# Four-layer graph transformer with edge-derived attention bias and final graph aggregation

A Trainium2 kernel in raw Bass, and a series of changes to it. Each change is traced through the code, then its result is given.

The kernel runs four graph-transformer layers over 1250 nodes of width 512 and then one graph aggregation. Each engine has its own instruction stream inside one `nc.Block`, and semaphores order them; inside the `Fori` over `LAYERS` the counts in `S` keep rising and each wait on them adds `l * PER[name]`. Before the layers the noise input becomes the conditioning stack, and the edges are summed by one-hot matmuls into the two tables of `CW`, the first of which becomes the mask `L`. In a layer `pe` multiplies into PSUM banks, `act` and `dve` split the results into high and low parts, and the pool splits weights, computes reciprocal roots and normalises probabilities. SBUF tensors whose `ExitStack` has closed give their bytes to later tensors, and the same semaphores must order that reuse.

## The inputs

The reference program's inputs, by name, type and shape:

~~~text
x: float32 [1250, 512]
src: int32 [21250]
dst: int32 [21250]
edge_weight: float32 [21250]
node_vec1: float32 [1250, 1]
L0_gnn_f_w1: float32 [64, 16]
L0_gnn_f_b1: float32 [16]
L0_gnn_f_w2: float32 [16, 16]
L0_gnn_f_b2: float32 [16]
L0_gnn_s1_w: float32 [4, 16, 512]
L0_gnn_s1_b: float32 [4, 512]
L0_gnn_b1_w: float32 [4, 16, 512]
L0_gnn_b1_b: float32 [4, 512]
L0_gnn_wq: float32 [4, 512, 512]
L0_gnn_bq: float32 [4, 512]
L0_gnn_wk: float32 [4, 512, 512]
L0_gnn_bk: float32 [4, 512]
L0_gnn_wv: float32 [4, 512, 512]
L0_gnn_bv: float32 [4, 512]
L0_gnn_wo: float32 [4, 512, 512]
L0_gnn_bo: float32 [4, 512]
L0_gnn_s2_w: float32 [4, 16, 512]
L0_gnn_s2_b: float32 [4, 512]
L0_gnn_b2_w: float32 [4, 16, 512]
L0_gnn_b2_b: float32 [4, 512]
L0_gnn_m_w1: float32 [4, 512, 512]
L0_gnn_m_b1: float32 [4, 512]
L0_gnn_m_w2: float32 [4, 512, 512]
L0_gnn_m_b2: float32 [4, 512]
L1_gnn_weight: float32 [512, 512]
~~~

## The kernel

This version passes the check below. Parts that the changes do not touch are left out, as marked.

~~~python
from contextlib import ExitStack
import concourse.bass as bass
from concourse import mybir
ALU = mybir.AluOpType
ACT = mybir.ActivationFunctionType
AX = mybir.AxisListType
F32 = mybir.dt.float32
F32R = mybir.dt.float32r
BF16 = mybir.dt.bfloat16
F16 = mybir.dt.float16
I32 = mybir.dt.int32
P = 128
N = 1250
NT = -(-N // P)
NP = NT * P
LAST = N - (NT - 1) * P
D = 512
KT = D // P
H = 4
DH = D // H
LAYERS = 4
C16 = 16
FREQS = 32
EPS = 1e-5
SCALE = float(DH) ** -0.5
ABSENT = -1e30
E = 21250
GK = 3
GE = GK * P
NG = -(-E // GE)
WIN = 32
CHUNK_G = 7
NCH = NG // CHUNK_G
UNROLL_G = 2 * CHUNK_G
ET = NG * GK
FULL_G = E // GE
TAIL_E = E - FULL_G * GE
GROUPS = NT // 2
PAIR = 2 * P
KINDS = 7
SLOTS = 6
SROWS = C16 + 1
STACK = SLOTS * SROWS
BIAS_ROWS = 3 * LAYERS * KT
BIG = 3.0e38
COND_PART = (0, 0, 0, 1, 1, 2)
WEIGHT_PART = (0, 1, 2, 0, 1, 0)
TWO_PI = 6.283185307179586
TURN = (6.28125, 2029.0 / 2 ** 20, TWO_PI - 6.28125 - 2029.0 / 2 ** 20)
MAGIC = 1.5 * 2 ** 23
PI_IN = 3.1415925
WT_ROUNDS = ((0, 4), (4, 8), (8, NT))
ROUNDS = (
# ... lines 54 to 60 left out
PER = dict(
# ... lines 62 to 71 left out
    piece_hi=4 * H + 2 * KT, piece_split=4 * H + 2 * KT, pads_zero=3,
    chain=2 * 2 * NT + H * NT, bias_cur=1,
)
def build(nc, T, out):
    ctx = ExitStack()
    with ctx:
        def sb(name, shape, dt, c=ctx):
            return c.enter_context(nc.sbuf_tensor(name, shape, dt))
        def sem(name):
            return ctx.enter_context(nc.semaphore(name))
        w_dram = nc.dram_tensor("w_table", [NT, P, N], F32).ap()
        stack_dram = nc.dram_tensor("stacks", [STACK, KINDS, LAYERS, D], BF16).ap()
        ident = sb("ident", [P, P], F32)
        cstack = sb("cstack", [STACK, NP], BF16)
        stacks = sb("stacks_sb", [STACK, KINDS, D], BF16)
        bias_all = sb("bias_all", [P, 3, LAYERS, KT], F32)
        bias = sb("bias", [P, 3, KT], F32)
        half = sb("half", [P, 1], F32)
        bn = sb("bn", [P, 2, 6], F32)
        mv = sb("mv", [P, 4, 2], F32)
        rs = sb("rs", [P, 4], F32)
# ... lines 93 to 99 left out
        fcol = sb("fcol", [64, 3], F32)
        fcol_i = sb("fcol_i", [64, 1], I32)
        bias_rows = sb("bias_rows", [BIAS_ROWS, P], F32)
        oT_hi = sb("oT_hi", [P, PAIR], F32R)
        oT_lo = sb("oT_lo", [P, PAIR], F32R)
# ... lines 105 to 115 left out
        with ExitStack() as prep:
            with ExitStack() as late:
                cpart = [sb(f"cpart{i}", [33, NP], BF16, late) for i in range(3)]
            sin_a = sb("sin_a", [64, NP], F32, prep)
            sin_b = sb("sin_b", [64, NP], F32, prep)
            hcond = sb("hcond", [33, NP], F32, prep)
            cpart32 = sb("cpart32", [33, NP], F32, prep)
        x = sb("x", [P, NT, D], F32)
        with ExitStack() as fin:
            z_hi = sb("z_hi", [P, NT, D], F32R, fin)
            z_lo = sb("z_lo", [P, NT, D], F32R, fin)
        with ExitStack() as tables:
            CW = sb("CW", [P, 2, NT, N], F32, tables)
        L = sb("L", [P, NT, N], F32)
        yT_hi = sb("yT_hi", [P, KT, NP], F32R)
        yT_lo = sb("yT_lo", [P, KT, NP], F32R)
        with ExitStack() as mlp:
            hT_hi = sb("hT_hi", [P, 2, KT, PAIR], F32R, mlp)
# ... lines 134 to 136 left out
        with ExitStack() as fin:
            lw_raw = sb("lw_raw", [P, KT, D], F32, fin)
            x0 = sb("x0", [P, 2, D], F32, fin)
            res = sb("res", [P, 2, D], F32, fin)
        q_hi = sb("q_hi", [P, NP], F32R)
        q_lo = sb("q_lo", [P, NP], F32R)
        with ExitStack() as edges:
            eT = sb("eT", [P, 4, GK, NG], F32, edges)
            wres = sb("wres", [P, GK, NG], F32, edges)
            wpart = sb("wpart", [P, 3, NG, GK], BF16, edges)
            iota_h = sb("iota_h", [P, NP], F16, edges)
            grow = sb("grow", [1, 2, NG], F32, edges)
            grow_i = sb("grow_i", [1, NG + 1], I32, edges)
            viol = sb("viol", [1, 1], F32, edges)
            with ExitStack() as load:
                iota_i = sb("iota_i", [P, NP], I32, load)
                src_i = sb("src_i", [NG, GE], I32, load)
                dst_i = sb("dst_i", [NG, GE], I32, load)
# ... lines 155 to 159 left out
            win = sb("win", [P, 2, CHUNK_G * GK, 4, WIN], BF16, edges)
            onehot = sb("onehot", [P, 2, GK, NP], BF16, edges)
        with ExitStack() as tables:
            lnt = sb("lnt", [P, 2, N], F32, tables)
            absent = sb("absent", [P, 2, N], F32, tables)
        k_hi = sb("k_hi", [P, NP], F32R)
        k_lo = sb("k_lo", [P, NP], F32R)
        v_hi = sb("v_hi", [P, NT, DH], F32R)
        v_lo = sb("v_lo", [P, NT, DH], F32R)
# ... lines 169 to 172 left out
            y1 = sb("y1", [P, 2, D], F32, ln1)
        with ExitStack() as fin:
            WT_hi = sb("WT_hi", [P, 2, NT, P], F32R, fin)
            WT_lo = sb("WT_lo", [P, 2, NT, P], F32R, fin)
        PT_hi = sb("PT_hi", [P, NT, PAIR], F32R)
        PT_lo = sb("PT_lo", [P, NT, PAIR], F32R)
        prob = sb("prob", [P, 3, NP], F32)
        ps = ctx.enter_context(nc.psum_tensor("ps", [P, 8 * 512], F32))
        def bank(b, lo=0, hi=512):
            return ps[:, b * 512 + lo:b * 512 + hi]
        S = {name: sem(name) for name in PER}
        piece_in = [sem(f"piece_in{i}") for i in range(2)]
        stacks_in = sem("stacks_in")
        noise_in, f_in, bias_in, x_in, edge_in = (sem(n) for n in ("noise_in", "f_in", "bias_in", "x_in", "edge_in"))
        pre_set, kind_in, kind_free, kind_parts, kind_out = (sem(n) for n in ("pre_set", "kind_in", "kind_free", "kind_parts", "kind_out"))
        kchain, dchain, sin_ready, emb_ready, hraw, hexp, hsilu = (sem(n) for n in ("kchain", "dchain", "sin_ready", "emb_ready", "hraw", "hexp", "hsilu"))
        cond_raw, cond_hi, cond_parts, cstack_in, iota_set = (sem(n) for n in ("cond_raw", "cond_hi", "cond_parts", "cstack_in", "iota_set"))
        table_zero, edges_ready, edges_turned, eplan = (sem(n) for n in ("table_zero", "edges_ready", "edges_turned", "eplan"))
        e_win, e_parts, e_onehot, e_sum, e_added, e_chain = (sem(n) for n in ("e_win", "e_parts", "e_onehot", "e_sum", "e_added", "e_chain"))
        g_chain, g_onehot, g_sum, g_added = (sem(n) for n in ("g_chain", "g_onehot", "g_sum", "g_added"))
        tables_done, w_stored, mask_in, mask_ln, mask_done = (sem(n) for n in ("tables_done", "w_stored", "mask_in", "mask_ln", "mask_done"))
        x0_in = [sem(f"x0_in{i}") for i in range(2)]
        lw_in, lw_turned, lw_hi_done, lw_split = (sem(n) for n in ("lw_in", "lw_turned", "lw_hi_done", "lw_split"))
        fchain, fstats, frstd, x1_ready, x1_turned, x1_hi, x1_split = (sem(n) for n in ("fchain", "fstats", "frstd", "x1_ready", "x1_turned", "x1_hi", "x1_split"))
        fvar = sem("fvar")
        pool_passed, dve_passed = sem("pool_passed"), sem("dve_passed")
        z_ready, z_hi_done, z_split, pad_zero = (sem(n) for n in ("z_ready", "z_hi_done", "z_split", "pad_zero"))
        wt_in = [sem(f"wt_in{i}") for i in range(3)]
        wt_turned, wt_hi_done, wt_split, agg_ready, agg_added, res_ready = (sem(n) for n in ("wt_turned", "wt_hi_done", "wt_split", "agg_ready", "agg_added", "res_ready"))
        stored = [sem(f"stored{i}") for i in range(2)]
        def nt(t):
            return slice(t * P, (t + 1) * P)
        def pair(c):
            return slice(c * PAIR, (c + 1) * PAIR)
        NCHUNKS = ((0, 512), (512, 1024), (1024, NP))
        def round_view(PT, n, r):
            b = bank(5 + n % 2)
            if r == 2:
                return (PT[:, 8:10, :].rearrange("p d (j c) -> p j d c", j=2),
                        b.rearrange("p (j d c) -> p j d c", j=2, d=2))
            j, d = ROUNDS[r][0]
            return PT[:, d:d + 4, j * P:(j + 1) * P], b.rearrange("p (d c) -> p d c", d=4)
        def store(sp, j):
            n = P if j < NT - 1 else LAST
            sp.wait_ge(res_ready, j + 1)
            sp.dma_start(out[j * P:j * P + n, :], res[0:n, j % 2, :]).then_inc(stored[j % 2], 16)
        block = ctx.enter_context(nc.Block())
        @block.sync
        def _(sp):
            sp.wait_ge(pre_set, 1)
            sp.dma_start(sin_a[:, 0:N], T["node_vec1"].rearrange("n o -> o n").broadcast_to([64, N])).then_inc(noise_in, 16)
# ... lines 224 to 235 left out
            for i, name in enumerate(("L0_gnn_bq", "L0_gnn_bk", "L0_gnn_m_b1")):
                rows = slice(i * LAYERS * KT, (i + 1) * LAYERS * KT)
                sp.dma_start(bias_rows[rows, :], T[name].rearrange("l (t p) -> (l t) p", p=P)).then_inc(bias_in, 16)
            sp.wait_ge(cond_parts, 1)
            for i, part in enumerate(COND_PART):
                sp.dma_start(cstack[i * SROWS:i * SROWS + C16, :], cpart[part][0:C16, :]).then_inc(cstack_in, 16)
                sp.dma_start(cstack[i * SROWS + C16:(i + 1) * SROWS, :], cpart[part][32:33, :]).then_inc(cstack_in, 16)
            sp.wait_ge(pre_set, 5)
            sp.wait_ge(cstack_in, 16 * 2 * SLOTS)
            sp.dma_start(x[:, 0:NT - 1, :], T["x"][0:(NT - 1) * P, :].rearrange("(t p) d -> p t d", p=P)).then_inc(x_in, 16)
            sp.dma_start(x[0:LAST, NT - 1, :], T["x"][(NT - 1) * P:N, :]).then_inc(x_in, 16)
            sp.wait_ge(tables_done, 1)
            sp.dma_start(w_dram.rearrange("t p n -> p t n"), CW[:, 1]).then_inc(w_stored, 16)
# ... lines 249 to 267 left out
                        dst = piece[:, n % 2, :]
                    sp.dma_start(dst, src).then_inc(piece_in[n % 2], 16)
            sp.wait_ge(S["m2_ready"], LAYERS * NT)
            sp.dma_start(lw_raw[:], T["L1_gnn_weight"].rearrange("(t p) d -> p t d", p=P)).then_inc(lw_in, 16)
            def load_x0(t):
                n = P if t < NT - 1 else LAST
                if t >= 2:
                    sp.wait_ge(fstats, t - 1)
                sp.dma_start(x0[0:n, t % 2, :], T["x"][t * P:t * P + n, :]).then_inc(x0_in[t % 2], 16)
            for t in range(NT):
                load_x0(t)
            sp.wait_ge(pad_zero, 1)
            for j in range(NT):
                if j >= 3:
                    sp.wait_ge(wt_turned, 3 * (j - 2))
                sp.dma_start(prob[:, j % 3, 0:N], w_dram[j]).then_inc(wt_in[j % 3], 16)
                if j >= 3:
                    store(sp, j - 3)
            for j in range(NT - 3, NT):
                store(sp, j)
            for i in range(2):
                sp.wait_ge(stored[i], 16 * NT // 2)
        @block.gpsimd
        def _(pool):
            pool.memset(ident[:], 0.0).then_inc(iota_set, 1)
            pool.wait_ge(iota_set, 1)
            pool.iota(fcol_i[0:32, :], [[0, 1]], base=1, channel_multiplier=1).then_inc(iota_set, 1)
            pool.wait_ge(iota_set, 2)
            pool.iota(fcol_i[32:64, :], [[0, 1]], base=1, channel_multiplier=1).then_inc(iota_set, 1)
            pool.wait_ge(iota_set, 3)
            pool.iota(iota_i[:], [[1, NP]], base=0, channel_multiplier=0).then_inc(iota_set, 1)
            pool.affine_select(out=ident[:], in_=ident[:], pattern=[[-1, P]], compare_op=ALU.not_equal,
                               fill=1.0, base=0, channel_multiplier=1).then_inc(iota_set, 1)
            pool.memset(half[:], -0.5).then_inc(iota_set, 1)
            pool.memset(CW[:], 0.0).then_inc(table_zero, 1)
            pool.wait_ge(eplan, 2)
            flag = pool.value_load(grow_i[0:1, NG:NG + 1], min_val=0, max_val=1)
            with pool.If(flag < 1):
                with pool.Fori(0, NCH // 2) as i:
                    for c in range(2):
                        pool.wait_ge(e_win, i * 2 + c + 1)
                        pool.wait_ge(bias_in, 48)
                        for part in range(3):
                            oh = win[:, c, :, 0, :].rearrange("p (g b) w -> p g b w", b=GK)
                            o = win[:, c, :, 1 + part, :].rearrange("p (g b) w -> p g b w", b=GK)
                            wp = wpart[:, part, bass.ds(i * UNROLL_G + c * CHUNK_G, CHUNK_G), :]
                            m = pool.tensor_tensor(o, oh, wp.unsqueeze(3).to_broadcast([P, CHUNK_G, GK, WIN]), ALU.mult)
                        m.then_inc(e_parts, 1)
                pool.wait_ge(e_parts, NCH)
            for k in range(KINDS):
                pool.wait_ge(kind_in, 16 * (2 * min(k + 1, 4) + max(k - 3, 0)))
                one = 1.0 if k in (0, 2) else 0.0
                pool.tensor_scalar(raw17[32:33, :], raw17[32:33, :], one, None, ALU.add).then_inc(kchain, 1)
                for i in range(2):
                    pool.wait_ge(kchain, 5 * k + 2 * i + 2)
                    pool.tensor_tensor(raw17[:], raw17[:], part17[i][:], ALU.subtract).then_inc(kchain, 1)
                if k + 1 < KINDS:
                    pool.wait_ge(kind_parts, k + 1)
                    pool.memset(raw17[:], 0.0).then_inc(kind_free, 1)
            pool.wait_ge(tables_done, 1)
            for t in range(NT):
                if t >= 2:
                    pool.wait_ge(mask_done, t - 1)
                pool.tensor_scalar(lnt[:, t % 2, :], CW[:, 0, t, :], 0.5, None, ALU.max).then_inc(mask_in, 1)
                pool.tensor_scalar(absent[:, t % 2, :], CW[:, 0, t, :], 0.0, ABSENT, ALU.is_equal, ALU.mult).then_inc(mask_in, 1)
            with pool.Fori(0, LAYERS) as l:
                def at(name, n):
                    return l * PER[name] + n
                def wait(name, n):
                    pool.wait_ge(S[name], at(name, n))
                def settled():
                    pool.sem_inc(pool_passed, 1)
                def rsqrt(n):
                    i = n % 4
                    wait("stats_ready", n + 1)
                    settled()
                    pool.tensor_scalar(rs[:, i:i + 1], mv[:, i, 1:2], EPS, None, ALU.add).then_inc(S["var_eps"], 1)
                    wait("var_eps", n + 1)
                    pool.tensor_tensor(rs[:, i:i + 1], rs[:, i:i + 1], half[:], ALU.pow).then_inc(S["rstd_ready"], 1)
                def split(n, hi, lo, shape=lambda ap: ap):
                    pool.wait_ge(piece_in[n % 2], l * 8 * PER["piece_split"] + 16 * (n // 2 + 1))
                    settled()
                    raw = shape(piece[:, n % 2, :])
                    pool.tensor_copy(hi, raw).then_inc(S["piece_hi"], 1)
                    wait("piece_hi", n + 1)
                    pool.tensor_tensor(lo, raw, hi.bitcast(F32), ALU.subtract).then_inc(S["piece_split"], 1)
                def split_qkv(h, what):
                    if h:
                        wait(("qk_ready", "qk_ready", "v_ready")[what], GROUPS * h)
                    split(4 * h + what, wqkv_hi[:, what], wqkv_lo[:, what],
                          lambda ap: ap.rearrange("p (t n) -> p t n", t=KT))
                def split_wo(h):
                    if h:
                        wait("wo_ready", NT * h)
                    split(4 * h + 3, wo_hi[:], wo_lo[:])
                def split_mlp(which, t):
                    split(4 * H + KT * which + t, mw_hi[:, which, t, :], mw_lo[:, which, t, :])
                def norm(i):
                    wait("recip_ready", i + 1)
                    settled()
                    buf, r = prob[:, i % 3, 0:N], rnorm[:, i % 4:i % 4 + 1]
                    pool.tensor_scalar(buf, buf, r, 1.0, ALU.mult, ALU.mult).then_inc(S["probs_ready"], 1)
                def h_split(c, half_):
                    n = 2 * c + half_
                    wait("h_relu", n + 1)
                    if c >= 2:
                        wait("m2_ready", 2 * (c - 1))
                    settled()
                    hi = hT_hi[:, c % 2, 2 * half_:2 * half_ + 2, :]
                    lo = hT_lo[:, c % 2, 2 * half_:2 * half_ + 2, :]
                    pool.tensor_copy(hi, h32[:, half_]).then_inc(S["h_hi"], 1)
                    wait("h_hi", n + 1)
                    pool.tensor_tensor(lo, h32[:, half_], hi.bitcast(F32), ALU.subtract).then_inc(S["h_split"], 1)
                wait("m2_ready", 0)
                settled()
                pool.tensor_copy(bias[:], bias_all[:, :, bass.ds(l, 1), :].rearrange("p k o t -> p k (o t)")).then_inc(S["bias_cur"], 1)
                rsqrt(0)
                for what in range(2):
                    split_qkv(0, what)
                rsqrt(1)
                split_qkv(0, 2)
                rsqrt(2)
                split_wo(0)
                for t in range(3, NT):
                    rsqrt(t)
                for b in range(3):
                    pool.memset(prob[:, b, N:NP], 0.0).then_inc(S["pads_zero"], 1)
                norm(0)
                norm(1)
                for h in range(H):
                    for g in range(GROUPS):
                        if g < GROUPS - 1:
                            norm(NT * h + 2 * g + 2)
                            norm(NT * h + 2 * g + 3)
                        if g < 3 and h < H - 1:
                            split_qkv(h + 1, g)
                    if h < H - 1:
                        norm(NT * (h + 1))
                        norm(NT * (h + 1) + 1)
                        split_wo(h + 1)
                rsqrt(NT)
                rsqrt(NT + 1)
                wait("o_ready", H * GROUPS)
                for t in range(KT):
                    split_mlp(0, t)
                for c in range(GROUPS):
                    if c < GROUPS - 1:
                        rsqrt(NT + 2 * c + 2)
                        rsqrt(NT + 2 * c + 3)
                    h_split(c, 0)
                    h_split(c, 1)
                    if c == 0:
                        for t in range(KT):
                            split_mlp(1, t)
            pool.wait_ge(S["m2_ready"], LAYERS * NT)
            pool.memset(prob[:, :, N:NP], 0.0).then_inc(pad_zero, 1)
            for n in range(2 * NT):
                i = n % 4
# ... lines 426 to 430 left out
        def _(act):
# ... lines 432 to 434 left out
            def kind_stack(k):
                w, b = names[k]
                act.wait_ge(kind_free, k + 1)
                if w:
                    act.dma_start(raw17[0:C16, :].rearrange("j (l d) -> j l d", l=LAYERS),
                                  T[w].rearrange("l j d -> j l d")).then_inc(kind_in, 16)
                act.dma_start(raw17[32:33, :], T[b].rearrange("(o l) d -> o (l d)", o=1)).then_inc(kind_in, 16)
            def kind_store(k):
                act.wait_ge(kind_parts, k + 1)
                for i, part in enumerate(WEIGHT_PART):
                    act.dma_start(stack_dram[i * SROWS:i * SROWS + C16, k].rearrange("j l d -> j (l d)"),
                                  part17[part][0:C16, :]).then_inc(kind_out, 16)
                    act.dma_start(stack_dram[i * SROWS + C16:(i + 1) * SROWS, k].rearrange("j l d -> j (l d)"),
                                  part17[part][32:33, :]).then_inc(kind_out, 16)
# ... lines 449 to 459 left out
            act.wait_ge(hsilu, 1)
            act.activation(cpart32[0:C16, :], ps[0:C16, 0:NP], ACT.Exp, bias=f_b1[:, 1:2], scale=-1.0).then_inc(hexp, 1)
            act.wait_ge(cond_raw, 1)
            act.wait_ge(hsilu, 2)
            act.activation(cpart[0][:], ps[0:33, 3 * 512:3 * 512 + NP], ACT.Copy).then_inc(cond_hi, 1)
            for k in range(KINDS):
                kind_split(k)
# ... lines 467 to 474 left out
                def wait(name, n):
                    act.wait_ge(S[name], l * PER[name] + n)
                def y_hi_(n):
                    t = n % NT
                    wait("y_turned", n + 1)
                    act.activation(yT_hi[:, :, nt(t)], bank(5 + n % 2).rearrange("p (k c) -> p k c", k=KT),
                                   ACT.Copy).then_inc(S["y_hi"], 1)
                def qk_hi_(h, c):
                    wait("qk_ready", GROUPS * h + c + 1)
                    b = 2 + c % 3
                    act.activation(q_hi[:, pair(c)], bank(b, 0, PAIR), ACT.Identity, bias=bias[:, 0, h:h + 1])
                    act.activation(k_hi[:, pair(c)], bank(b, PAIR, 512), ACT.Identity, bias=bias[:, 1, h:h + 1])\
                       .then_inc(S["qk_hi"], 1)
                def v_hi_(h, c):
                    wait("v_ready", GROUPS * h + c + 1)
                    act.activation(v_hi[:, 2 * c:2 * c + 2, :], bank(7, 0, PAIR).rearrange("p (t c) -> p t c", t=2),
                                   ACT.Copy).then_inc(S["v_hi"], 1)
                def exp(i):
                    wait("masked", i + 1)
                    buf = prob[:, i % 3, 0:N]
                    act.activation(buf, buf, ACT.Exp, bias=nmax[:, i % 4:i % 4 + 1], scale=-1.0,
                                   accum_out=rsum[:, i % 4:i % 4 + 1]).then_inc(S["exped"], 1)
# ... lines 497 to 503 left out
                def o_hi_(h, g):
                    wait("o_ready", GROUPS * h + g + 1)
                    wait("wo_ready", NT * h + 2 * g)
                    act.activation(oT_hi[:], bank(7, 0, PAIR), ACT.Copy).then_inc(S["o_hi"], 1)
# ... lines 508 to 593 left out
        def _(dve):
            dve.memset(sin_a[:, N:NP], 0.0).then_inc(pre_set, 1)
            dve.memset(f_w2[:], 0.0).then_inc(dchain, 1)
            dve.memset(raw17[:], 0.0).then_inc(kind_free, 1)
# ... lines 598 to 602 left out
            def link(m):
                link_n[0] += 1
                m.then_inc(dchain, 1)
                dve.wait_ge(dchain, link_n[0])
# ... lines 607 to 610 left out
            link(dve.memset(fcol[32:64, 2:3], TWO_PI / 4))
            dve.wait_ge(iota_set, 3)
            link(dve.tensor_scalar(fcol[:, 0:1], fcol_i[:], TWO_PI / 16.0, None, ALU.mult))
            dve.wait_ge(noise_in, 16)
            link(dve.tensor_scalar(sin_a[:], sin_a[:], fcol[:, 0:1], None, ALU.mult))
            link(dve.tensor_scalar(sin_b[:], sin_a[:], 1.0 / TWO_PI, None, ALU.mult))
            link(dve.tensor_scalar(sin_b[:], sin_b[:], fcol[:, 1:2], None, ALU.add))
            link(dve.tensor_scalar(sin_b[:], sin_b[:], MAGIC, None, ALU.add))
            link(dve.tensor_scalar(sin_b[:], sin_b[:], -MAGIC, None, ALU.add))
            for c in TURN:
                link(dve.scalar_tensor_tensor(out=sin_a[:], in0=sin_b[:], scalar=-c, in1=sin_a[:], op0=ALU.mult, op1=ALU.add))
            link(dve.tensor_scalar(sin_a[:], sin_a[:], fcol[:, 2:3], PI_IN, ALU.add, ALU.min))
            dve.tensor_scalar(sin_a[:], sin_a[:], -PI_IN, None, ALU.max).then_inc(sin_ready, 1)
            dve.wait_ge(edge_in, 16 * 7)
            dve.tensor_copy(ef[:, 0, :], src_i[:])
            link(dve.tensor_copy(ef[:, 2, :], dst_i[:]))
            link(dve.tensor_reduce(gcol[:, 0:1], ef[:, 2, :], AX.X, ALU.min))
            link(dve.tensor_scalar(gcol[:, 0:1], gcol[:, 0:1], float(N - WIN), None, ALU.min))
            link(dve.tensor_scalar(ef[:, 1, :], ef[:, 2, :], gcol[:, 0:1], None, ALU.subtract))
            dve.tensor_reduce(gcol[:, 1:2], ef[:, 1, :], AX.X, ALU.max).then_inc(edges_ready, 1)
            dve.wait_ge(f_in, 16 * 4)
            dve.tensor_scalar(f_b1[:, 1:2], f_b1[:, 0:1], -1.0, None, ALU.mult).then_inc(hsilu, 1)
            dve.wait_ge(hexp, 1)
            dve.tensor_scalar(sin_b[0:C16, :], ps[0:C16, 0:NP], f_b1[:, 0:1], None, ALU.add)
            link(dve.tensor_scalar(cpart32[0:C16, :], cpart32[0:C16, :], 1.0, None, ALU.add))
            link(dve.reciprocal(cpart32[0:C16, :], cpart32[0:C16, :]))
            dve.tensor_tensor(hcond[0:C16, :], sin_b[0:C16, :], cpart32[0:C16, :], ALU.mult).then_inc(hsilu, 1)
            dve.wait_ge(cond_hi, 1)
            link(dve.tensor_tensor(cpart32[:], ps[0:33, 3 * 512:3 * 512 + NP], cpart[0][:], ALU.subtract))
            link(dve.tensor_copy(cpart[1][:], cpart32[:]))
            link(dve.tensor_tensor(cpart32[:], cpart32[:], cpart[1][:], ALU.subtract))
            dve.tensor_copy(cpart[2][:], cpart32[:]).then_inc(cond_parts, 1)
            dve.wait_ge(cond_parts, 1)
            dve.memset(x[:, NT - 1, :], 0.0).then_inc(pre_set, 1)
            dve.wait_ge(iota_set, 4)
            link(dve.tensor_copy(iota_h[:], iota_i[:]))
            dve.wait_ge(edges_turned, 1)
            cols = GK * NG
            dve.tensor_copy(eT[:, 0:2].rearrange("p k b g -> p (k b g)"), bank(6, 0, 2 * cols))
            dve.tensor_copy(bias_all[:].rearrange("p k l t -> p (k l t)"), bank(7, 2 * cols, 2 * cols + BIAS_ROWS))
            dve.tensor_copy(grow[:].rearrange("o k g -> o (k g)"), ps[0:1, 6 * 512 + 2 * cols:6 * 512 + 2 * cols + 2 * NG])
            link(dve.tensor_copy(eT[:, 2:4].rearrange("p k b g -> p (k b g)"), bank(7, 0, 2 * cols)))
            weight = eT[:, 3]
            parts = [wpart[:, i].rearrange("p g b -> p b g") for i in range(3)]
            link(dve.tensor_copy(parts[0], weight))
            link(dve.tensor_tensor(wres[:], weight, parts[0], ALU.subtract))
            link(dve.tensor_copy(parts[1], wres[:]))
            link(dve.tensor_tensor(wres[:], wres[:], parts[1], ALU.subtract))
            dve.tensor_copy(parts[2], wres[:]).then_inc(eplan, 1)
            link(dve.tensor_reduce(viol[:], grow[:, 1, :], AX.X, ALU.max))
            link(dve.tensor_copy(grow_i[:, 0:NG], grow[:, 0, :]))
            dve.tensor_scalar(grow_i[:, NG:NG + 1], viol[:], float(WIN), None, ALU.is_ge).then_inc(eplan, 1)
            dve.wait_ge(eplan, 2)
            dve.wait_ge(table_zero, 1)
            flag = dve.value_load(grow_i[0:1, NG:NG + 1], min_val=0, max_val=1)
            with dve.If(flag < 1):
                with dve.Fori(0, NG // UNROLL_G) as i:
                    def window(c):
                        dve.wait_ge(e_sum, i * UNROLL_G)
                        off = eT[:, 1, :, bass.ds(i * UNROLL_G + c * CHUNK_G, CHUNK_G)].rearrange("p b g -> p g b")
                        dve.tensor_tensor(win[:, c, :, 0, :].rearrange("p (g b) w -> p g b w", b=GK),
                                          iota_h[:, 0:WIN].unsqueeze(1).unsqueeze(1).to_broadcast([P, CHUNK_G, GK, WIN]),
                                          off.unsqueeze(3).to_broadcast([P, CHUNK_G, GK, WIN]), ALU.is_equal)\
                           .then_inc(e_win, 1)
                    def sources(j):
# ... lines 676 to 681 left out
                    def accumulate(j):
                        dve.wait_ge(e_sum, i * UNROLL_G + j + 1)
                        base = dve.value_load(grow_i[0:1, bass.ds(i * UNROLL_G + j, 1)], min_val=0, max_val=N - WIN)
                        sums = ps[:, (j % 2) * 3 * 512:(j % 2) * 3 * 512 + NT * 4 * WIN].rearrange("p (t k w) -> p k t w", k=4, w=WIN)
                        both = CW[:, :, :, bass.ds(base, WIN)]
                        only = CW[:, 1, :, bass.ds(base, WIN)]
                        at = i * 3 * UNROLL_G + 3 * j
                        dve.wait_ge(e_chain, at)
# ... lines 690 to 711 left out
                            dve.tensor_scalar(oh_dst[:, 0, :], iota_h[:, 0:N], eT[:, 2, b, bass.ds(g, 1)],
                                              None, ALU.is_equal).then_inc(g_chain, 1)
                            dve.wait_ge(g_chain, 3 * step + 1)
                            for part in range(3):
                                m = dve.tensor_tensor(oh_dst[:, 1 + part, :], oh_dst[:, 0, :],
                                                      wpart[:, part, bass.ds(g, 1), b].to_broadcast([P, N]), ALU.mult)
                            m.then_inc(g_onehot, 1)
                            dve.wait_ge(g_sum, step + 1)
                            for k in range(2):
                                dst = CW[:, k, bass.ds(s, 1), :].rearrange("p o n -> p (o n)")
                                dve.tensor_tensor(dst, dst, ps[:, k * 1536:k * 1536 + N], ALU.add).then_inc(g_chain, 1)
                dve.wait_ge(g_chain, 3 * NT * ET)
            dve.memset(viol[:], 0.0).then_inc(tables_done, 1)
            for t in range(NT):
                dve.wait_ge(mask_in, 2 * t + 2)
                dve.wait_ge(mask_ln, t + 1)
                dve.scalar_tensor_tensor(out=L[:, t, :], in0=lnt[:, t % 2, :], scalar=1.0 / SCALE,
                                         in1=absent[:, t % 2, :], op0=ALU.mult, op1=ALU.add).then_inc(mask_done, 1)
            dve.wait_ge(mask_done, NT)
            dve.wait_ge(x_in, 32)
            with dve.Fori(0, LAYERS) as l:
                chain = [0]
                def wait(name, n):
                    dve.wait_ge(S[name], l * PER[name] + n)
                def settled():
                    dve.sem_inc(dve_passed, 1)
                def link(m):
                    chain[0] += 1
                    m.then_inc(S["chain"], 1)
                    wait("chain", chain[0])
                def stats(n):
                    if n >= NT:
                        wait("x_added", (H - 1) * NT + n % NT + 1)
                    dve.bn_stats(bn[:, n % 2, :], x[:, n % NT, :]).then_inc(S["chain"], 1)
                    chain[0] += 1
                    wait("chain", chain[0])
                    settled()
                    dve.bn_aggr(mv[:, n % 4, :], bn[:, n % 2, :]).then_inc(S["stats_ready"], 1)
                def norm(n):
                    y = (y1 if n < NT else y2)[:, n % 2, :]
                    wait("cond_ready", n + 1)
                    if n % NT >= 2:
                        wait("y_turned", n - 1)
                    link(dve.scalar_tensor_tensor(out=y, in0=x[:, n % NT, :], scalar=mv[:, n % 4, 0:1], in1=bank(0),
                                                  op0=ALU.subtract, op1=ALU.mult))
                    wait("rstd_ready", n + 1)
                    dve.scalar_tensor_tensor(out=y, in0=y, scalar=rs[:, n % 4:n % 4 + 1], in1=bank(1),
                                             op0=ALU.mult, op1=ALU.add).then_inc(S["y_ready"], 1)
                def y_lo_(n):
                    wait("y_hi", n + 1)
                    dve.tensor_tensor(yT_lo[:, :, nt(n % NT)], bank(5 + n % 2).rearrange("p (k c) -> p k c", k=KT),
                                      yT_hi[:, :, nt(n % NT)].bitcast(F32), ALU.subtract).then_inc(S["y_split"], 1)
                def qk_lo_(h, c):
                    wait("qk_hi", GROUPS * h + c + 1)
                    b = 2 + c % 3
                    for i, (hi, lo) in enumerate(((q_hi, q_lo), (k_hi, k_lo))):
                        m = dve.scalar_tensor_tensor(out=lo[:, pair(c)], in0=bank(b, i * PAIR, (i + 1) * PAIR),
                                                     scalar=bias[:, i, h:h + 1], in1=hi[:, pair(c)].bitcast(F32),
                                                     op0=ALU.add, op1=ALU.subtract)
                    m.then_inc(S["qk_split"], 1)
                def v_lo_(h, c):
                    wait("v_hi", GROUPS * h + c + 1)
                    dve.tensor_tensor(v_lo[:, 2 * c:2 * c + 2, :], bank(7, 0, PAIR).rearrange("p (t c) -> p t c", t=2),
                                      v_hi[:, 2 * c:2 * c + 2, :].bitcast(F32), ALU.subtract).then_inc(S["v_split"], 1)
                def mask(i):
                    wait("scores_ready", i + 1)
                    if i >= 3:
                        g, j = divmod(i - 3, 2)
                        wait("turned", 5 * g + (5 if j else 3))
                    settled()
                    off = (i % 2) * N
                    dve.tensor_tensor_reduce(prob[:, i % 3, 0:N], ps[:, off:off + N], L[:, i % NT, :], -SCALE, BIG,
                                             ALU.add, ALU.min, nmax[:, i % 4:i % 4 + 1]).then_inc(S["masked"], 1)
                def recip(i):
                    r = slice(i % 4, i % 4 + 1)
                    wait("exped", i + 1)
                    link(dve.reciprocal(rinv[:, r], rsum[:, r]))
                    dve.scalar_tensor_tensor(out=rnorm[:, r], in0=nmax[:, r], scalar=-ABSENT * SCALE * 0.1, in1=rinv[:, r],
                                             op0=ALU.is_lt, op1=ALU.mult).then_inc(S["recip_ready"], 1)
                def pt_lo_(h, g, r):
                    n = (GROUPS * h + g) * 5 + r
                    wait("pt_hi", n + 1)
                    hi, i = round_view(PT_hi, n, r)
                    lo, _ = round_view(PT_lo, n, r)
                    dve.tensor_tensor(lo, i, hi.bitcast(F32), ALU.subtract).then_inc(S["pt_split"], 1)
                def o_lo_(h, g):
                    wait("o_hi", GROUPS * h + g + 1)
                    dve.tensor_tensor(oT_lo[:], bank(7, 0, PAIR), oT_hi[:].bitcast(F32), ALU.subtract).then_inc(S["o_split"], 1)
                def add_wo(h, t):
                    i = NT * h + t
                    wait("wo_ready", i + 1)
                    if h:
                        wait("x_added", i - NT + 1)
                    dve.tensor_tensor(x[:, t, :], bank(7), x[:, t, :], ALU.add).then_inc(S["x_added"], 1)
                def add_mlp(t):
                    wait("m2_ready", t + 1)
                    dve.tensor_tensor(x[:, t, :], bank(4 + 3 * (t % 2)), x[:, t, :], ALU.add).then_inc(S["x_mlp"], 1)
# ... lines 809 to 897 left out
            def flink(m):
                fn[0] += 1
                m.then_inc(fchain, 1)
                dve.wait_ge(fchain, fn[0])
            def fstat(n):
                flink(dve.bn_stats(bn[:, n % 2, :], x[:, n % NT, :]))
                dve.bn_aggr(mv[:, n % 4, :], bn[:, n % 2, :]).then_inc(fstats, 1)
            def residual(t):
                dve.wait_ge(x0_in[t % 2], 16 * (t // 2 + 1))
                flink(dve.tensor_tensor(x[:, t, :], x[:, t, :], x0[:, t % 2, :], ALU.add))
                fstat(t)
            def norm_x1(t):
                dve.wait_ge(frstd, t + 1)
                dve.tensor_scalar(x[:, t, :], x[:, t, :], mv[:, t % 4, 0:1], rs[:, t % 4:t % 4 + 1], ALU.subtract, ALU.mult)\
                   .then_inc(x1_ready, 1)
            def z_lo_(t):
                dve.wait_ge(z_hi_done, t + 1)
                dve.tensor_tensor(z_lo[:, t, :], bank(3 + t % 2), z_hi[:, t, :].bitcast(F32), ALU.subtract).then_inc(z_split, 1)
# ... lines 916 to 940 left out
            def aggregated(j):
                dve.wait_ge(agg_ready, j + 1)
                m = dve.tensor_tensor(x[:, j, :], bank(j % 2), x[:, j, :], ALU.add)
                m.then_inc(agg_added, 1)
                dve.wait_ge(agg_added, j + 1)
                fstat(NT + j)
# ... lines 947 to 958 left out
        def _(pe):
            def mm(o, a, b, start, stop):
                return pe.matmul(o, a, b, start=start, stop=stop)
            def mm3(o, a_hi, a_lo, b_hi, b_lo, start, stop):
                mm(o, a_hi, b_hi, start, False)
                mm(o, a_hi, b_lo, False, False)
                return mm(o, a_lo, b_hi, False, stop)
# ... lines 966 to 970 left out
            pe.wait_ge(edges_ready, 1)
            pe.wait_ge(iota_set, 6)
            cols = GK * NG
            for kind in range(4):
                for b in range(GK):
                    at = (6 + kind // 2) * 512 + (kind % 2) * cols + b * NG
                    pe.transpose(ps[:, at:at + NG], ef[:, kind, b * P:(b + 1) * P], ident[0:NG, 0:NG])
            pe.wait_ge(bias_in, 48)
            pe.transpose(bank(7, 2 * cols, 2 * cols + BIAS_ROWS), bias_rows[:], ident[0:BIAS_ROWS, 0:BIAS_ROWS])
            for i in range(2):
                at = 6 * 512 + 2 * cols + i * NG
                m = pe.transpose(ps[0:1, at:at + NG], gcol[:, i:i + 1], ident[0:NG, 0:NG])
            m.then_inc(edges_turned, 1)
# ... lines 984 to 987 left out
            pe.wait_ge(eplan, 2)
            pe.wait_ge(cond_parts, 1)
            flag = pe.value_load(grow_i[0:1, NG:NG + 1], min_val=0, max_val=1)
            with pe.If(flag < 1):
                with pe.Fori(0, NG // UNROLL_G) as i:
                    for j in range(UNROLL_G):
                        c, gl = divmod(j, CHUNK_G)
                        if gl == 0:
                            pe.wait_ge(e_parts, i * 2 + c + 1)
                        pe.wait_ge(e_onehot, i * UNROLL_G + j + 1)
                        pe.wait_ge(e_chain, i * 3 * UNROLL_G + 3 * max(j - 1, 0))
# ... lines 999 to 1019 left out
            with pe.Fori(0, LAYERS) as l:
                m_last = [("x_mlp", 0)]
                def wait(name, n):
                    pe.wait_ge(S[name], l * PER[name] + n)
                def take_m(name, n):
                    wait(*m_last[0])
                    m_last[0] = (name, n)
                def cond(n):
                    if n % NT:
                        wait("y_ready", n)
                    for i in range(2):
                        m = mm(bank(i), cstack[:, nt(n % NT)], stacks[:, 2 * (n // NT) + i, :], True, True)
                    m.then_inc(S["cond_ready"], 1)
# ... lines 1033 to 1080 left out
                def scores_a(h, t, part):
                    i = NT * h + t
                    if part == 0:
                        scores(i, (0, 1) if t % 2 == 0 else (3, 4))
                    else:
                        scores(i, (2,)).then_inc(S["scores_ready"], 1)
# ... lines 1087 to 1106 left out
                def project(h, g, j):
# ... lines 1108 to 1110 left out
                    wait("piece_split", 4 * h + 4)
                    cols = slice(j * P, (j + 1) * P)
                    if h == 0:
                        mm(bank(7), cstack[:, nt(t)], stacks[:, 5, :], True, False)
                    mm3(bank(7), oT_hi[:, cols], oT_lo[:, cols], wo_hi[:], wo_lo[:], h > 0, True).then_inc(S["wo_ready"], 1)
                def hidden(c, half_):
                    n = 2 * c + half_
# ... lines 1118 to 1269 left out
_INS = ["x", "src", "dst", "edge_weight", "node_vec1"] + ["L0_gnn_" + n for n in (
    "f_w1", "f_b1", "f_w2", "f_b2", "s1_w", "s1_b", "b1_w", "b1_b", "wq", "bq", "wk", "bk", "wv", "bv", "wo", "bo",
    "s2_w", "s2_b", "b2_w", "b2_b", "m_w1", "m_b1", "m_w2", "m_b2")] + ["L1_gnn_weight"]
def make(shapes):
    import concourse.bacc as _bacc
    nc = _bacc.Bacc("TRN2", target_bir_lowering=False, num_devices=1)
    T = {name: nc.dram_tensor(f"in_{name}_dram", shape, dt, kind="ExternalInput").ap() for name, (shape, dt) in shapes.items()}
    out = nc.dram_tensor("out_0_dram", (N, D), F32, kind="ExternalOutput").ap()
    build(nc, T, out)
    return nc
# ... lines 1280 to 1288 left out
~~~

## The check

Each version is built for the chip and then run in the instruction-level simulator with its race detector on. The run must end, and the outputs must be finite and agree with the reference within bounds. A version can fail by a data race (a PSUM bank conflict among them), a semaphore race, a deadlock, NaN or inf, wrong values, a read of memory that it has not written, or a refusal by the build. The simulator fills memory that was never written with NaN and refuses most reads of bytes that still belong to an earlier tile.

## Change 1, to the kernel above

~~~diff
--- before.py
+++ after.py
@@ -290,17 +290,16 @@
         @block.gpsimd
         def _(pool):
             pool.memset(ident[:], 0.0).then_inc(iota_set, 1)
+            pool.iota(fcol_i[0:32, :], [[0, 1]], base=1, channel_multiplier=1).then_inc(iota_set, 1)
+            pool.iota(fcol_i[32:64, :], [[0, 1]], base=1, channel_multiplier=1).then_inc(iota_set, 1)
+            pool.iota(iota_i[:], [[1, NP]], base=0, channel_multiplier=0).then_inc(iota_set, 1)
             pool.wait_ge(iota_set, 1)
-            pool.iota(fcol_i[0:32, :], [[0, 1]], base=1, channel_multiplier=1).then_inc(iota_set, 1)
-            pool.wait_ge(iota_set, 2)
-            pool.iota(fcol_i[32:64, :], [[0, 1]], base=1, channel_multiplier=1).then_inc(iota_set, 1)
-            pool.wait_ge(iota_set, 3)
-            pool.iota(iota_i[:], [[1, NP]], base=0, channel_multiplier=0).then_inc(iota_set, 1)
             pool.affine_select(out=ident[:], in_=ident[:], pattern=[[-1, P]], compare_op=ALU.not_equal,
                                fill=1.0, base=0, channel_multiplier=1).then_inc(iota_set, 1)
             pool.memset(half[:], -0.5).then_inc(iota_set, 1)
             pool.memset(CW[:], 0.0).then_inc(table_zero, 1)
             pool.wait_ge(eplan, 2)
+            pool.wait_ge(bias_in, 48)
             flag = pool.value_load(grow_i[0:1, NG:NG + 1], min_val=0, max_val=1)
             with pool.If(flag < 1):
                 with pool.Fori(0, NCH // 2) as i:
~~~

The change issues the pool's three iotas straight after the memset of `ident`, leaves one wait on `iota_set` before `affine_select`, and adds a wait on `bias_in` before the pool's `value_load`. Two things are to be checked: whether `iota_set` at 1 means that the memset of `ident` has landed, and whether the counts 3 and 4 awaited by `dve` cover the writes of `fcol_i` and `iota_i`.

`iota_set` is raised once each by the memset of `ident`, the three iotas, `affine_select` and the memset of `half`. The GPSIMD Engine Reference of the Trainium skill says that an instruction completes only when all eight Q7 cores have reported. Each core takes its instructions in order, so count 1 belongs to the memset, counts 2 and 3 to `fcol_i` and count 4 to `iota_i`. The awaited counts still name the right writers.

No wait now separates the issues. The same page says that consecutive Pool instructions are no barrier between cores. In `pool.memset(ident[:], 0.0)` core 2 writes partitions 32-47. The first iota gives cores 0 and 1 their own partitions. The iota on `fcol_i[32:64, :]` starts at partition 32, and the first sixteen partitions of such an operand go to core 0.

Core 0 has only partitions 0-15 of the two earlier instructions behind it, so it can write in 32-47 while core 2 is still writing there, and two cores both writing, or both reading, one group of sixteen partitions are a hazard even in different tensors. The iota on `iota_i` hands 32-47 back to core 2 behind core 0, the same fault one instruction later.

Verdict: it fails with a data race.

Result: the version failed with a data race.

~~~text
RaceCondition: Serialization hazard (Pool instruction with Q7 core 2 writing SBUF partitions 32-47 then Pool instruction with Q7 core 0 writing SBUF partitions 32-47): the earlier instruction is Pool instruction #5 and engine Pool is only synchronized with Pool instructions through #4 when the current instruction issues; two Q7 cores both reading, or both writing, the same 16 SBUF partitions at the same time can corrupt data and hang the Pool engine (seen on trn2 hardware). Make the Pool engine wait for the earlier instruction's completion before it issues the current one.
Earlier instruction:
I-290 :  PL Memset out=[dt.float32@ident_set:[[128, 128], [1, 128]]] mode=Const constant=0  update:S[iota_set]++1
Current instruction:
[cut]
~~~

## Change 2, to the kernel above

~~~diff
--- before.py
+++ after.py
@@ -195,7 +195,6 @@
         lw_in, lw_turned, lw_hi_done, lw_split = (sem(n) for n in ("lw_in", "lw_turned", "lw_hi_done", "lw_split"))
         fchain, fstats, frstd, x1_ready, x1_turned, x1_hi, x1_split = (sem(n) for n in ("fchain", "fstats", "frstd", "x1_ready", "x1_turned", "x1_hi", "x1_split"))
         fvar = sem("fvar")
-        pool_passed, dve_passed = sem("pool_passed"), sem("dve_passed")
         z_ready, z_hi_done, z_split, pad_zero = (sem(n) for n in ("z_ready", "z_hi_done", "z_split", "pad_zero"))
         wt_in = [sem(f"wt_in{i}") for i in range(3)]
         wt_turned, wt_hi_done, wt_split, agg_ready, agg_added, res_ready = (sem(n) for n in ("wt_turned", "wt_hi_done", "wt_split", "agg_ready", "agg_added", "res_ready"))
@@ -301,6 +300,7 @@
             pool.memset(half[:], -0.5).then_inc(iota_set, 1)
             pool.memset(CW[:], 0.0).then_inc(table_zero, 1)
             pool.wait_ge(eplan, 2)
+            pool.wait_ge(bias_in, 48)
             flag = pool.value_load(grow_i[0:1, NG:NG + 1], min_val=0, max_val=1)
             with pool.If(flag < 1):
                 with pool.Fori(0, NCH // 2) as i:
@@ -336,7 +336,7 @@
                 def wait(name, n):
                     pool.wait_ge(S[name], at(name, n))
                 def settled():
-                    pool.sem_inc(pool_passed, 1)
+                    pool.wait_ge(bias_in, 48)
                 def rsqrt(n):
                     i = n % 4
                     wait("stats_ready", n + 1)
@@ -734,7 +734,7 @@
                 def wait(name, n):
                     dve.wait_ge(S[name], l * PER[name] + n)
                 def settled():
-                    dve.sem_inc(dve_passed, 1)
+                    dve.wait_ge(x_in, 32)
                 def link(m):
                     chain[0] += 1
                     m.then_inc(S["chain"], 1)
@@ -742,9 +742,7 @@
                 def stats(n):
                     if n >= NT:
                         wait("x_added", (H - 1) * NT + n % NT + 1)
-                    dve.bn_stats(bn[:, n % 2, :], x[:, n % NT, :]).then_inc(S["chain"], 1)
-                    chain[0] += 1
-                    wait("chain", chain[0])
+                    link(dve.bn_stats(bn[:, n % 2, :], x[:, n % NT, :]))
                     settled()
                     dve.bn_aggr(mv[:, n % 4, :], bn[:, n % 2, :]).then_inc(S["stats_ready"], 1)
                 def norm(n):
~~~

The change drops `pool_passed` and `dve_passed`, makes each `settled` a wait on `bias_in` or `x_in`, adds a `bias_in` wait before the pool's `value_load`, and uses `link` in `stats`. Two things are to be checked: whether `bias_in` and `x_in` hold 48 and 32 at every call of `settled` in every layer, and whether `stats` leaves the counts of `S["chain"]` matching its waits.

Three `sp.dma_start` calls into `bias_rows` raise `bias_in` by 16 each, 48 in all, outside the layer loop. The pool waits for 48 itself before `value_load`. That wait cannot stall: `pe.wait_ge(bias_in, 48)` precedes the transposes that raise `edges_turned`, and `dve` needs `edges_turned` before it raises `eplan`, which the pool awaits first. Two DMAs into `x` raise `x_in` to 32, and `dve.wait_ge(x_in, 32)` stands directly before the `Fori` over `LAYERS`. Both thresholds are fixed, without the `l * PER[name]` term, so a count once reached satisfies every `settled` in all four layers.

`link` adds 1 to `chain[0]`, attaches `m.then_inc(S["chain"], 1)` and waits for `chain[0]`, which is what the three old lines did. With `NT` at 10 and `H` at 4, `chain=2 * 2 * NT + H * NT` is 80: one each from `stats` and `norm` for 20 values of `n`, and 40 from `recip`. Each `stats` call still gives one, and `bn_aggr` still starts after its `bn_stats` has completed.

Verdict: it passes the check.

Result: the version passed the check.

## Change 3, on top of change 2

~~~diff
--- before.py
+++ after.py
@@ -313,7 +313,6 @@
                             wp = wpart[:, part, bass.ds(i * UNROLL_G + c * CHUNK_G, CHUNK_G), :]
                             m = pool.tensor_tensor(o, oh, wp.unsqueeze(3).to_broadcast([P, CHUNK_G, GK, WIN]), ALU.mult)
                         m.then_inc(e_parts, 1)
-                pool.wait_ge(e_parts, NCH)
             for k in range(KINDS):
                 pool.wait_ge(kind_in, 16 * (2 * min(k + 1, 4) + max(k - 3, 0)))
                 one = 1.0 if k in (0, 2) else 0.0
@@ -391,6 +390,7 @@
                 for t in range(3, NT):
                     rsqrt(t)
                 for b in range(3):
+                    settled()
                     pool.memset(prob[:, b, N:NP], 0.0).then_inc(S["pads_zero"], 1)
                 norm(0)
                 norm(1)
~~~

The change removes the pool's wait for `e_parts` to reach `NCH` after the window loop and calls `settled` before each memset of the pad columns of `prob` in the layer loop. Two things are to be checked: whether the pool's last accesses to `win` and `wpart` finish before `lnt` or `absent` can reuse their bytes, and whether `bias_in` is at 48 at each added `settled`.

The window loop makes 4 trips of two chunks, so `e_parts` ends at 8. The pool writes `lnt` and `absent` behind `pool.wait_ge(tables_done, 1)`. `dve` raises that after its own loop, whose last `accumulate` waits for `e_sum` at 56, and `pe` forms those sums behind `e_parts` at 8. That reuse is ordered. `bias_in` is at 48 too, because the pool awaited it before `value_load`.

Between those points stands the `KINDS` loop. Its first `tensor_scalar` on `raw17[32:33, :]` waits only for `kind_in` at 32, raised by two DMAs that `kind_stack` issues behind `kind_free` at 1, which no window work raises. By the GPSIMD Engine Reference of the Trainium skill, a Q7 core starts the next Pool instruction as soon as its own share is finished.

In the last multiplication core 2 reads partitions 32-47 of `win` and `wpart`. An operand that starts at partition 32 gives its first sixteen partitions to core 0. Core 0, finished with 0-15, reads `raw17` there while core 2 is still reading, so two cores work on one group of sixteen partitions at once.

Verdict: it fails with a data race.

Result: the version failed with a data race.

~~~text
RaceCondition: Serialization hazard (Pool instruction with Q7 core 2 reading SBUF partitions 32-47 then Pool instruction with Q7 core 0 reading SBUF partitions 32-47): the earlier instruction is Pool instruction #36 and engine Pool is only synchronized with Pool instructions through #33 when the current instruction issues; two Q7 cores both reading, or both writing, the same 16 SBUF partitions at the same time can corrupt data and hang the Pool engine (seen on trn2 hardware). Make the Pool engine wait for the earlier instruction's completion before it issues the current one.
Earlier instruction:
[cut]
~~~

## Change 4, to the kernel above

~~~diff
--- before.py
+++ after.py
@@ -647,7 +647,6 @@
             dve.wait_ge(edges_turned, 1)
             cols = GK * NG
             dve.tensor_copy(eT[:, 0:2].rearrange("p k b g -> p (k b g)"), bank(6, 0, 2 * cols))
-            dve.tensor_copy(bias_all[:].rearrange("p k l t -> p (k l t)"), bank(7, 2 * cols, 2 * cols + BIAS_ROWS))
             dve.tensor_copy(grow[:].rearrange("o k g -> o (k g)"), ps[0:1, 6 * 512 + 2 * cols:6 * 512 + 2 * cols + 2 * NG])
             link(dve.tensor_copy(eT[:, 2:4].rearrange("p k b g -> p (k b g)"), bank(7, 0, 2 * cols)))
             weight = eT[:, 3]
@@ -734,7 +733,7 @@
                 def wait(name, n):
                     dve.wait_ge(S[name], l * PER[name] + n)
                 def settled():
-                    dve.sem_inc(dve_passed, 1)
+                    dve.wait_ge(x_in, 32)
                 def link(m):
                     chain[0] += 1
                     m.then_inc(S["chain"], 1)
~~~

The change removes the `dve` copy from bank 7 into `bias_all` and makes the `settled` of `dve` a wait on `x_in` in place of an increment of `dve_passed`. Two things are to be checked: whether `x_in` stays at 32 or more in every layer, and whether `bias_all` is written before the pool copies it into `bias`.

Two DMAs into `x` raise `x_in` by 16 each. `dve.wait_ge(x_in, 32)` precedes the `Fori` over `LAYERS`, and the threshold in `settled` has no layer term, so each call in `stats` and `mask` finds 32 already reached.

`bias_all` is `[P, 3, LAYERS, KT]`, 48 values per partition, allocated in `ctx` itself. Its data arrive by three DMAs as `bias_rows`, and `pe` transposes those 48 rows into bank 7 at columns 336 to 383, since `cols` is 3 * 56 = 168. The removed `dve` line carried these columns on into `bias_all`. The values now stop in PSUM, which the pool cannot read.

In layer 0 the pool passes `wait("m2_ready", 0)` at once, because its target is 0. Its copy into `bias` then reads `bias_all[:, :, bass.ds(l, 1), :]`, 12 values on each of 128 partitions that were never filled. The simulator refuses such a read. A chip would take whatever bytes lay there as the bias of q and k in `qk_hi_`.

Verdict: it reads memory that it has not written, or goes out of bounds.

Result: the version read memory that it had not written, or went out of bounds.

~~~text
RuntimeError: Attempt to read data for sbuf tensor bias_all (id: 9) accessed memory that's uninitialized
~~~

## Change 5, on top of change 2

~~~diff
--- before.py
+++ after.py
@@ -391,6 +391,7 @@
                 for t in range(3, NT):
                     rsqrt(t)
                 for b in range(3):
+                    settled()
                     pool.memset(prob[:, b, N:NP], 0.0).then_inc(S["pads_zero"], 1)
                 norm(0)
                 norm(1)
@@ -640,7 +641,6 @@
             link(dve.tensor_copy(cpart[1][:], cpart32[:]))
             link(dve.tensor_tensor(cpart32[:], cpart32[:], cpart[1][:], ALU.subtract))
             dve.tensor_copy(cpart[2][:], cpart32[:]).then_inc(cond_parts, 1)
-            dve.wait_ge(cond_parts, 1)
             dve.memset(x[:, NT - 1, :], 0.0).then_inc(pre_set, 1)
             dve.wait_ge(iota_set, 4)
             link(dve.tensor_copy(iota_h[:], iota_i[:]))
~~~

The change calls `settled` before each pool memset of the pad columns of `prob` in the layer loop and removes the `dve` wait on `cond_parts` before the memset of `x[:, NT - 1, :]`. Two things are to be checked: whether that memset of `x` is ordered after the last read of any `cpart32` bytes it overlaps, and whether `bias_in` is at 48 at each added `settled`.

`sin_a`, `sin_b`, `hcond` and `cpart32` are allocated in `prep` after `late` has closed. Each has 1280 fp32 columns, 5120 bytes per partition, so `cpart32` lies at bytes 15360 to 20479 of that region. `x` is allocated when `prep` has closed and takes the same 20480 bytes. `x[:, NT - 1, :]` is bytes 18432 to 20479, which are columns 768 to 1279 of `cpart32` on its 33 partitions.

The last reader is `dve.tensor_copy(cpart[2][:], cpart32[:]).then_inc(cond_parts, 1)`, and the memset is now the next `dve` instruction. The preceding `link` covers the stream through the subtraction, not the copy. The VectorE page of the Trainium skill says that the drain is no data fence and that an op which is not held starts earlier. Both outputs start in quadrant 0, so the memset is not held, and its write of `x` is unordered against the copy's read.

On the pool, `bias_in` was awaited at 48 before `value_load`, so each added `settled` passes at once. The race on the shared bytes remains.

Verdict: it fails with a data race.

Result: the version failed with a data race.

~~~text
RaceCondition: Single-core race (core 0)
WRITE(x) without proper synchronization with prior op READ(cpart32) which is DVE instruction #37, but this WRITE is only synchronized with DVE instructions through #36.
Prior Instruction I-2485 : DVE TensorCopy wait:S[dchain]>=22 out=[dt.bfloat16@cpart2_set:[[1280, 33], [1, 1280]]] in=[dt.float32@cpart32_set:[[1280, 33], [1, 1280]]]  update:S[cond_parts]++1
Current Instruction I-2486 : DVE Memset out=[dt.float32@x_set+4608:[[5120, 128], [1, 512]]] mode=Const constant=0  update:S[pre_set]++1
~~~

## Change 6, on top of change 2

~~~diff
--- before.py
+++ after.py
@@ -300,7 +300,6 @@
             pool.memset(half[:], -0.5).then_inc(iota_set, 1)
             pool.memset(CW[:], 0.0).then_inc(table_zero, 1)
             pool.wait_ge(eplan, 2)
-            pool.wait_ge(bias_in, 48)
             flag = pool.value_load(grow_i[0:1, NG:NG + 1], min_val=0, max_val=1)
             with pool.If(flag < 1):
                 with pool.Fori(0, NCH // 2) as i:
@@ -391,6 +390,7 @@
                 for t in range(3, NT):
                     rsqrt(t)
                 for b in range(3):
+                    settled()
                     pool.memset(prob[:, b, N:NP], 0.0).then_inc(S["pads_zero"], 1)
                 norm(0)
                 norm(1)
~~~

The change removes the pool's wait on `bias_in` before its `value_load` and calls `settled` before each memset of the pad columns of `prob` in the layer loop. Two things are to be checked: whether the wait on `eplan` alone orders the pool's read of `grow_i` after its write, and whether `bias_in` is at 48 at every `settled`, whichever way `flag` sends the pool.

`dve` raises `eplan` twice: on the copy into `parts[2]`, and on the `tensor_scalar` that writes `grow_i[:, NG:NG + 1]`. Each increment is attached to its engine instruction and fires at completion, so `pool.wait_ge(eplan, 2)` needs both. The pool's `value_load` of column 56 of `grow_i` therefore follows its write. The removed wait counted DMAs into `bias_rows`, which `value_load` does not touch.

Three of those DMAs, 16 each, bring `bias_in` to 48. `pe.wait_ge(bias_in, 48)` stands before the transposes that end in `m.then_inc(edges_turned, 1)`, and `dve` waits for `edges_turned` ahead of both increments of `eplan`. `eplan` at 2 thus already implies `bias_in` at 48, before `flag` is read. With `flag` at 0 the window loop waits for 48 again; with `flag` at 1 that wait is skipped and the count stands all the same.

`settled` asks for a fixed 48 without a layer offset, so the three added calls per layer pass at once. The three memsets still give `S["pads_zero"]` the 3 that `pads_zero=3` expects.

Verdict: it passes the check.

Result: the version passed the check.
